# A change to a kernel

A Trainium2 kernel in raw Bass. Each change is traced through the code before it is run; then its result is given, and at the end why.

## The inputs

From the reference program:

~~~python
kernel_name = 'mk_gnn_preln_d2_gnn_r8_59b4fa'
~~~

The reference program's inputs, by name, type and shape:

~~~text
x: float32 [6250, 128]
src: int32 [106250]
dst: int32 [106250]
edge_type_16: int32 [106250]
L0_gnn_W1: float32 [128, 128]
L0_gnn_b1: float32 [128]
L0_gnn_W2: float32 [128, 128]
L0_gnn_b2: float32 [128]
L1_gnn_edge_emb_W: float32 [16, 32]
L1_gnn_msg_W: float32 [128, 160]
L1_gnn_msg_b: float32 [128]
L1_gnn_upd_W: float32 [128, 128]
L1_gnn_upd_b: float32 [128]
L1_gnn_ln_g: float32 [128]
L1_gnn_ln_b: float32 [128]
~~~

## The kernel

This version passes the check below. Parts that the changes do not touch are left out, as marked.

~~~python
import concourse.bass as bass
from concourse import mybir
from contextlib import ExitStack
from collections import namedtuple
P = 128
C = 8
GE = C * P
GROUPS_STEP = 4
STEPS_MAIN = 13
BLOCK_C = GROUPS_STEP * C
GROUPS = 2 * STEPS_MAIN * GROUPS_STEP
Early = namedtuple("Early", "start v blocks groups first")
def gnn_program(nc, N, x, src, dst, first_dst, etype_cols, etype, W1T, b1, W2T, b2, embT, msgWT, msg_b,
# ... lines 14 to 21 left out
    F = x.shape[1]
    TILES = x.shape[0] // P
    SPILL = 3
    BUCKETS = TILES + SPILL
# ... lines 26 to 38 stand in the diff
    UNITS = []
    while sum(map(len, UNITS)) < BUCKETS:
        at = sum(map(len, UNITS))
        UNITS.append(range(at, at + (7 if len(UNITS) < 4 else 6)))
    U, J = len(UNITS), 7
    assert sum(map(len, UNITS)) == BUCKETS and U % 2 == 0
# ... lines 45 to 52 left out
    K3 = 3
    ctx = ExitStack()
    with ctx:
        def sb(name, shape, dt=fp32):
            return ctx.enter_context(nc.sbuf_tensor(name, shape, dt))
# ... lines 58 to 61 left out
        tab = [nc.dram_tensor(f"table{k}", (TILES * P, F if k == 2 else K3 * F), fp32 if k == 2 else bf16,
                              kind="Internal").ap() for k in range(LAYERS)]
        tab_v = [t.rearrange("(t p) f -> p t f", p=P) for t in tab]
# ... lines 65 to 72 stand in the diff
        dst_all = sb("dst_all", [P, GROUPS * C], i32)
        base_all = sb("base_all", [P, GROUPS], i32)
        rel = sb("rel", [P, GROUPS * C])
        far = sb("far", [P, GROUPS * C])
        tile_no = sb("tile_no", [P, BLOCK_COLS, 2], fp16)
# ... lines 78 to 89 stand in the diff
        far_w = sb("far_w", [P, C])
        fb_idx_cols = sb("fb_idx_cols", [P, C], i32)
        columns = sb("columns", [P, P])
        columns_b = sb("columns_b", [P, P], bf16)
        columns1_b = sb("columns1_b", [P, WIN_B], bf16)
        columns1 = sb("columns1", [P, WIN_B])
# ... lines 96 to 113 left out
        b2_all = sb("b2_all", [P, F])
        msg_all = sb("msg_all", [P, F])
# ... lines 116 to 123 stand in the diff
                  for r in rows]
# ... lines 125 to 130 stand in the diff
        x_or_cnt = sb("x_or_cnt", [P, COLS])
        cnt = x_or_cnt[:, :]
        xres = x_or_cnt[:, 0:TILES * F].rearrange("p (t f) -> p t f", f=F)
        htab = sb("htab", [P, TILES, K3 * F], bf16)
# ... lines 135 to 161 left out
        picked = [take([P, J, K3 * F], bf16, 2) for _ in range(2)]
        BC = BLOCK_C
# ... lines 164 to 174 left out
        dst_hot_f = [take([P, J, WIN_B]) for _ in range(2)]
        messages = [take([P, J, F]) for _ in range(2)]
# ... lines 177 to 188 left out
        BC, T = BLOCK_C, TILES
# ... lines 190 to 212 left out
        tile_row = sb("tile_row", [P, TP], fp16)
        digit_mask = sb("digit_mask", [DIGIT, DIGIT, DIGIT], bf16)
# ... lines 215 to 221 stand in the diff
        table_ps = banks[:, 3, 64:64 + 2 * BUCKETS]
        code_T_ps = banks[0:BUCKETS, 3, 256:512]
        pick_ps = [banks[:, 4 + k, 0:K3 * F] for k in range(4)]
        type_ps = banks[:, 2:4, :].rearrange("p b (c f) -> p (b c) f", f=F)
        message_ps = [banks[:, 4 + 2 * s:6 + 2 * s, :].rearrange("p b (t f) -> p (b t) f", f=F) for s in range(2)]
        post_ps = [banks[:, 4 + k, :].rearrange("p (t f) -> p t f", f=F) for k in range(4)]
# ... lines 228 to 245 left out
        far_swapped = sem("far_swapped")
# ... lines 247 to 257 left out
        block_added = sem("block_added")
        group_counted = sem("group_counted")
        block_counted_in = sem("block_counted_in")
        src_loaded = sems("src_loaded", U)
# ... lines 262 to 266 left out
        pick_read = sem("pick_read")
# ... lines 268 to 280 left out
        code_T_stored = sem("code_T_stored")
# ... lines 282 to 339 left out
        MARGIN = 40
# ... lines 341 to 360 left out
        class Count:
# ... lines 362 to 371 left out
            def here(self, times=1):
                return self(times, times)
            def before(self, times=1):
                return self(times, 0)
# ... lines 376 to 385 left out
        part = lambda k: slice(k * F, (k + 1) * F)
# ... lines 387 to 401 left out
        def early_units(layer):
            half = node_of(FIRST[layer])
            ready = []
            for v in range(NV):
                begin, end = tiles_of(v)[0] * P, (tiles_of(v)[-1] + 1) * P + MARGIN
                if end <= half:
                    blocks = [b for b in range(NB[layer]) if node_of(b * GROUPS_STEP) >= end]
                    ready += [(b * U + 1, v, b, 0) for b in blocks[:1]]
                elif begin >= half + MARGIN:
                    groups = [k for k in range(NG[layer]) if node_of(FIRST[layer] + k) >= end]
# ... lines 412 to 428 left out
        EARLY = (None, early_units(1), early_units(2))
# ... lines 430 to 444 left out
        def at_least(layer):
            low = [0] * GROUPS
            for e in EARLY[layer]:
                end = (tiles_of(e.v)[-1] + 1) * P
# ... lines 449 to 455 left out
        def at_most(layer):
            begin = min([tiles_of(e.v)[0] * P for e in EARLY[layer] if e.groups] + [COLS])
# ... lines 458 to 473 left out
        def _(sp):
            sp.dma_start(src_all[:, :], src).then_inc(edges_in, 16)
            sp.dma_start(dst_all[:, :], dst).then_inc(edges_in, 16)
            sp.dma_start(base_all[:, :], first_dst.partition_broadcast(P)).then_inc(edges_in, 16)
            sp.dma_start(far[:, 0:BLOCK_COLS].bitcast(i32), etype_cols[:, 0:BLOCK_COLS]).then_inc(edges_in, 16)
# ... lines 479 to 491 left out
            def store_codes(b, n):
                sp.wait_ge(code_T_ready, n)
                for k, to in enumerate((src_tab, type_tab)):
                    sp.dma_start(to[bass.ds(b, 1), :, :].rearrange("a t s -> (a t) s"), code_T[:, k * P:(k + 1) * P])\
                        .then_inc(code_T_stored, 16)
# ... lines 497 to 543 left out
            def load_unit(layer, b, u):
                slots = len(UNITS[u]) * P
                for k, (tab_, to) in enumerate(((src_tab, src_in), (type_tab, btypes_in))):
                    if k == 0 or layer == 2:
                        sp.dma_start(to[u % 2][:, 0:slots],
                                     tab_[bass.ds(b, 1), UNITS[u][0]:UNITS[u][-1] + 1, :].rearrange("a t s -> a (t s)")
                                     .broadcast_to([P, slots])).then_inc(src_loaded[u], 16)
# ... lines 551 to 553 left out
            for layer in range(LAYERS):
                def step(b, first):
                    c = Count(sp, layer, b, first)
                    for u in range(U):
                        if layer == 1:
                            early_stores(b * U + u)
                        elif layer == 2:
# ... lines 561 to 566 stand in the diff
                            load_unit(layer, b, u)
                        if layer == 2 and u % 2 == 0:
                            gi = u // 2
                            if gi > 1 or not first:
                                sp.wait_ge(types_hot_ready[(gi + 2) % 4], b if gi < 2 else b + 1)
# ... lines 572 to 578 stand in the diff
                    for u in range(2):
                        sp.wait_ge(src_hot_ready, (OFF[layer] + NB[layer]) * U + u - 1)
# ... lines 581 to 589 left out
                if layer == 1:
# ... lines 591 to 611 left out
                    sp.wait_ge(pick_done, BUCKETS * (OFF[1] + NB[1]))
# ... lines 613 to 625 left out
            with sp.If(sp.value_load(flag[0:1, 0:1], min_val=0, max_val=P) > 0):
                sp.wait_ge(block_added, OFF[2] + NB[2])
# ... lines 628 to 643 left out
                load_h2(i)
            for i in range(NE[2], NV):
# ... lines 646 to 652 stand in the diff
                nc.gpsimd.iota(to, pattern, base=base, channel_multiplier=mult,
                               allow_small_or_imprecise_dtypes=True).then_inc(consts, 1)
            iota(columns[:, :], [[1, P]], 0, 0)
            iota(columns_b[:, :], [[1, P]], 0, 0)
            iota(columns1_b[:, :], [[1, WIN_B]], 1, 0)
            iota(columns1[:, :], [[1, WIN_B]], 1, 0)
# ... lines 659 to 702 left out
            for i in range(STEPS):
                for h in range(2):
                    pool.wait_ge(rest_h[h], i + 1)
                    nc.gpsimd.tensor_copy(htab[:, tiles(i, h), part(1)], rslot[h]).then_inc(second_h[h], 1)
# ... lines 707 to 713 left out
            for layer in range(LAYERS):
# ... lines 715 to 750 left out
                if layer == 1:
                    for i in range(NE[1], NV):
# ... lines 753 to 756 left out
                        nc.gpsimd.tensor_tensor(h2_e[i % 2][:, 0:n, :], h_of(i)[:, 0:n, :], all_tiles(upd_all, v),
                                                ALU.add).then_inc(h2_made, 1)
                        nc.gpsimd.tensor_tensor(xres[:, in_unit(v), :], xres[:, in_unit(v), :], all_tiles(b_all, v),
                                                ALU.add).then_inc(x_biased, 1)
# ... lines 761 to 763 left out
        def _(act):
# ... lines 765 to 775 left out
            def first_parts(i, h, layer, what, value):
                what.then_inc(h_ready[h], 1)
                act.wait_ge(h_ready[h], i * 2 + (layer * 2 * STEPS + 1))
                nc.scalar.activation(htab[:, tiles(i, h), part(0)], value[h], ACT.Copy).then_inc(h_ready[h], 1)
# ... lines 780 to 785 stand in the diff
                        if v >= SLOTS:
                            act.wait_ge(rest_made, v - SLOTS + 1)
# ... lines 788 to 829 left out
            def source_first(i):
# ... lines 831 to 834 left out
                nc.scalar.activation(parts_of(i)[:, :, part(0)], o_of(i)[:, 0:n, :], ACT.Copy).then_inc(first_part, 1)
            def source_second(i):
                n = len(tiles_of(ORDER[1][i]))
                act.wait_ge(rest_made, NV + i + 1)
                nc.scalar.activation(parts_of(i)[:, :, part(1)], r_of(i)[:, 0:n, :], ACT.Copy).then_inc(second_part, 1)
# ... lines 840 to 852 left out
            def sources_again():
                for i, e in enumerate(EARLY[1]):
# ... lines 855 to 866 left out
                    nc.scalar.activation(parts_e[0][:, 0:n, part(0)], o_e[0][:, 0:n, :], ACT.Copy).then_inc(again, 1)
                    act.wait_ge(again, first + 19)
                    nc.scalar.activation(parts_e[0][:, 0:n, part(1)], r_e[0][:, 0:n, :], ACT.Copy).then_inc(again, 1)
# ... lines 870 to 923 left out
            for layer in range(LAYERS):
# ... lines 925 to 931 stand in the diff
                        elif layer == 2:
                            early_last(b * U + u)
                        if layer < 2:
                            for j, t in enumerate(UNITS[u]):
                                act.wait_ge(pick_done, c.bucket(t))
                                nc.scalar.activation(picked[u % 2][:, j, :], pick_ps[t % 4], ACT.Copy)\
# ... lines 938 to 968 left out
        def _(pe):
            def mm(to, left, right, start=True, stop=True):
                return nc.tensor.matmul(to, left, right, start=start, stop=stop)
# ... lines 972 to 1010 left out
            def block_count(b):
                pe.wait_ge(spread_ready, b + 1)
                if b > 0:
                    pe.wait_ge(block_counted_in, b)
                mm(bcnt_ps, ones[0:DIGIT, :], spread.rearrange("p a b -> p (a b)")).then_inc(block_counted, 1)
            def pick(layer, c, u, j):
                t, slots = UNITS[u][j], slice(j * P, (j + 1) * P)
                left = src_hot[u % 2][:, slots]
                tile = t if t < TILES else bass.ds(c.first_tile + (t - TILES), 1)
                if layer < 2:
                    return mm(pick_ps[t % 4], left, htab[:, tile, :])
                to = message_ps[u % 2][:, j, :]
# ... lines 1023 to 1036 stand in the diff
                    last = mm(ps[:, j, :], agg[:, nodes_of(t)], (None, w2, wu)[layer][:, :])
                return last
# ... lines 1039 to 1046 left out
            def early_products(at):
                for i, e in enumerate(EARLY[1]):
                    if at == e.start:
                        if e.blocks:
                            pe.wait_ge(block_added, OFF[1] + e.blocks)
                        if e.groups:
                            pe.wait_ge(group_added, GOFF[1] + e.groups)
# ... lines 1054 to 1067 left out
            mm(setup_ps[:, 0:F], emb[:, :, :].rearrange("e k t -> e (k t)"), wt[:, :]).then_inc(setup_done, 1)
# ... lines 1069 to 1072 left out
            for layer in range(LAYERS):
                def unit(c, u):
                    if u < U:
# ... lines 1076 to 1083 stand in the diff
                                pe.wait_ge(messages_ready, c.unit(u - 2, since=2))
                            for j in range(len(UNITS[u])):
                                last = pick(layer, c, u, j)
                            last.then_inc(unit_picked, 1)
# ... lines 1088 to 1094 stand in the diff
                        if u < U and j < len(UNITS[u]):
                            t = UNITS[u][j]
                            if t >= 4 or not c.none:
                                pe.wait_ge(pick_read, c.bucket(t - 4))
                            pick(layer, c, u, j).then_inc(pick_done, 1)
# ... lines 1100 to 1106 stand in the diff
                    c = Count(pe, layer, b, first)
                    c.first_tile = pe.value_load(first_tile[0:1, bass.ds(b * GROUPS_STEP, 1)], min_val=0,
                                                 max_val=TILES - SPILL)
                    for u in range(U):
                        k = group_at(layer, b * U + u)
# ... lines 1112 to 1114 left out
                        if layer == 2 and u in GROUP_HOT:
                            gt = GROUP_HOT.index(u)
                            pe.wait_ge(types_hot_ready[gt], b + 1)
                            if gt > 0 or not first:
                                pe.wait_ge(pre_ready[(gt - 1) % 4], b if gt == 0 else b + 1)
# ... lines 1120 to 1132 stand in the diff
                        this = Group(layer, k)
                        pe.wait_ge(hot_ready[this.ring], this.done)
# ... lines 1135 to 1147 left out
                        if layer == 2 and unit_at(k) is not None:
                            i, half = unit_at(k)
                            if EARLY[2][i].blocks:
                                pe.wait_ge(block_added, OFF[2] + EARLY[2][i].blocks)
# ... lines 1152 to 1164 left out
                if layer == 0:
                    pe.wait_ge(far_ready, 1)
                    mm(setup_ps[0:1, F:F + 1], far_one[:, 0:1], ones[:, 0:1]).then_inc(setup_done, 1)
# ... lines 1168 to 1218 left out
                for v in range(NV):
# ... lines 1220 to 1225 left out
                    if v == 1:
                        pe.wait_ge(count_rows_in, 32)
                        mm(degree_ps, count_rows[:, :], ident[0:TILES, 0:TILES]).then_inc(degree_done, 1)
        @block.vector
        def _(dve):
            steps = Steps(dve)
            V = nc.vector
            def chained(*instructions):
                for make in instructions:
                    steps.done(make())
                    steps.wait()
# ... lines 1237 to 1242 left out
            def mean_and_var():
# ... lines 1244 to 1252 left out
                V.scalar_tensor_tensor(out=var[:, :], in0=var[:, :], scalar=1.0 / F, in1=std[:, :],
                                       op0=ALU.mult, op1=ALU.add).then_inc(stats_ready, 1)
            def make_norm(k):
                dve.wait_ge(std_ready, k + 1)
                chained(lambda: V.reciprocal(rstd[k][:, :], std[:, :]))
                V.scalar_tensor_tensor(out=nmr[k][:, :], in0=mean[:, :], scalar=-1.0, in1=rstd[k][:, :],
                                       op0=ALU.mult, op1=ALU.mult).then_inc(norm_ready, 1)
            def rests(i, layer, value, first=False):
                for h in range(2):
# ... lines 1262 to 1264 left out
                    V.tensor_tensor(rslot[h], value[h], htab[:, tiles(i, h), part(0)], ALU.subtract).then_inc(rest_h[h], 1)
# ... lines 1266 to 1270 left out
            def split_over_partitions(value, p0, p1, p2, f0, f1, mask, to):
                chained(lambda: V.tensor_copy(p0, value),
# ... lines 1273 to 1276 left out
                        lambda: V.scalar_tensor_tensor(out=f1, in0=p1, scalar=mask[:, 1:2], in1=f0,
                                                       op0=ALU.mult, op1=ALU.add))
                return V.scalar_tensor_tensor(out=to, in0=p2, scalar=mask[:, 2:3], in1=f1, op0=ALU.mult, op1=ALU.add)
            per_group = lambda a: a[:, :].rearrange("p (g c) -> p g c", c=C)
            spare_rows = rows[0][:, :, :].rearrange("p c f -> p (c f)").bitcast(fp32)
            int_a, int_b = (spare_rows[:, k * BLOCK_COLS:(k + 1) * BLOCK_COLS].bitcast(i32) for k in range(2))
# ... lines 1283 to 1288 stand in the diff
                steps.done(V.memset(tile_ext[:, :, 0:2], 0.0))
                chained(lambda: V.tensor_single_scalar(int_a, block_src, 7, op=ALU.arith_shift_right),
                        lambda: V.tensor_copy(tile_no[:, :, :], int_a.unsqueeze(2).broadcast_to([P, BLOCK_COLS, 2])))
                steps.done(V.memset(scan_mask[:, :, 0:1], 0.0))
            def edge_codes(k):
# ... lines 1294 to 1302 left out
                elif k == 3:
                    chained(lambda: V.tensor_single_scalar(float_c, block_rel, 0.0, op=ALU.is_ge),
                            lambda: V.scalar_tensor_tensor(out=float_c, in0=block_rel, scalar=float(WIN_B - 1), in1=float_c,
                                                           op0=ALU.is_le, op1=ALU.mult))
                elif k == 4:
                    chained(lambda: V.scalar_tensor_tensor(out=codes[:, 1, :], in0=block_rel, scalar=1.0, in1=float_c,
                                                           op0=ALU.add, op1=ALU.mult),
# ... lines 1310 to 1323 stand in the diff
            twos = lambda a: a.rearrange("p i (k two) -> p i k two", two=2)
            def of_pairs(to, numbers, pairs, op):
                n, size = to.shape[1], to.shape[2]
                return V.tensor_tensor(twos(to), twos(numbers), pairs.unsqueeze(2).broadcast_to([P, n, size // 2, 2]), op)
            by_tile = lambda row: row.unsqueeze(1).broadcast_to([P, T, BC])
            every = lambda row, n: row[:, :].unsqueeze(1).broadcast_to([P, n, row.shape[1]])
            def sort_tiles(b):
                of_pairs(tile_by_col, every(tile_row, BC), tile_no[:, b * BC:(b + 1) * BC, :], ALU.is_equal).then_inc(in_tile_ready, 1)
# ... lines 1332 to 1346 left out
            def sort_ranks(b):
                left = T
                while left > 13:
                    half = left // 2
                    steps.wait()
                    steps.done(V.tensor_tensor(in_ranks[:, 0:half, :], in_ranks[:, 0:half, :], in_ranks[:, left - half:left, :], ALU.add))
                    left -= half
                steps.wait()
                chained(lambda: V.tensor_reduce(out=rank1[:, b * BC:(b + 1) * BC],
# ... lines 1356 to 1362 stand in the diff
                        lambda: V.scalar_tensor_tensor(out=placed, in0=above, scalar=0.0, in1=spill, op0=ALU.is_ge, op1=ALU.mult),
                        lambda: V.scalar_tensor_tensor(out=placed, in0=above, scalar=float(SPILL - 1), in1=placed,
                                                       op0=ALU.is_le, op1=ALU.mult),
                        lambda: V.tensor_tensor(placed, placed, near, ALU.add),
                        lambda: V.scalar_tensor_tensor(out=above, in0=here, scalar=1.0, in1=placed, op0=ALU.add, op1=ALU.mult),
# ... lines 1368 to 1385 left out
            def sort_codes(b, k, own=None):
                rank = rank1[:, bass.ds(b * BC, BC)]
                near, beyond, spill, slot = (sort_small[:, i, :] for i in range(4))
# ... lines 1389 to 1424 left out
            def sort_turned(b, n, stored_before):
                dve.wait_ge(code_T_done, n)
                if stored_before is not None:
                    dve.wait_ge(code_T_stored, stored_before)
                V.tensor_copy(code_T, code_T_ps).then_inc(code_T_ready, 1)
            def types_of_rows(k):
# ... lines 1431 to 1441 left out
                else:
                    split_over_partitions(product, type_p[:, 0, :], type_p[:, 1, :], type_p[:, 2, :], type_f[:, 0, :],
                                          type_f[:, 1, :], masks, type_rows[:, :]).then_inc(type_rows_ready, 1)
# ... lines 1445 to 1536 left out
            def source_biased(i):
# ... lines 1538 to 1542 left out
                V.tensor_tensor(h2_e[i % 2][:, 0:n, :], h_e[i % 2][:, 0:n, :], all_of(upd_all, v), ALU.add).then_inc(h2_made, 1)
                V.tensor_tensor(xres[:, in_unit(v), :], xres[:, in_unit(v), :], all_of(b_all, v), ALU.add).then_inc(x_biased, 1)
# ... lines 1545 to 1576 left out
            def rows_again():
                for i, e in enumerate(EARLY[1]):
# ... lines 1579 to 1601 left out
                    V.tensor_tensor(h2_e[0][:, 0:n, :], h_e[0][:, 0:n, :], all_of(upd_all, e.v), ALU.add).then_inc(again, 1)
                    dve.wait_ge(again, first + 12)
                    V.tensor_tensor(xres[:, own, :], xres[:, own, :], all_of(b_all, e.v), ALU.add).then_inc(again, 1)
                    dve.wait_ge(again, first + 18)
                    V.tensor_tensor(r_e[0][:, 0:n, :], o_e[0][:, 0:n, :], parts_e[0][:, 0:n, part(0)], ALU.subtract).then_inc(again, 1)
# ... lines 1607 to 1614 left out
            def last_scaled(i):
# ... lines 1616 to 1618 left out
                V.tensor_tensor(z_e[i % 3][:, 0:n, :], z_e[i % 3][:, 0:n, :], all_of(g_all, v), ALU.mult).then_inc(z_scaled, 1)
# ... lines 1620 to 1629 left out
            def last_again():
                for i, e in enumerate(EARLY[2]):
# ... lines 1632 to 1652 left out
                    V.tensor_tensor(z[:, 0:n, :], z[:, 0:n, :], all_of(g_all, e.v), ALU.mult).then_inc(again, 1)
# ... lines 1654 to 1656 left out
            for layer in range(LAYERS):
                def window_add(at, size, ps, cps, groups, blocks, added, counted):
                    base = dve.value_load(base_all[0:1, bass.ds(at, 1)], min_val=0, max_val=N)
                    window = bass.ds(base, size)
                    if groups:
                        dve.wait_ge(group_added, groups)
                    if blocks:
                        dve.wait_ge(block_added, blocks)
                    V.tensor_tensor(agg[:, window], agg[:, window], ps, ALU.add).then_inc(added, 1)
                    if layer == 0:
                        if groups:
                            dve.wait_ge(group_counted, groups)
                        if blocks:
                            dve.wait_ge(block_counted_in, blocks)
                        V.tensor_tensor(cnt[:, window], cnt[:, window], cps, ALU.add).then_inc(counted, 1)
# ... lines 1672 to 1681 left out
                def last_adds(b):
                    k = group_at(layer, (b + 1) * U - 1)
                    blocks = OFF[layer] + b
                    if k is not None:
                        group_add(k, blocks)
                    dve.wait_ge(unit_summed, (blocks + 1) * U)
# ... lines 1688 to 1694 stand in the diff
                    def source_hot(u):
                        dve.wait_ge(src_loaded[u], c.here(16) if layer < 2 else c(32, 32 - 16 * OFF[2]))
# ... lines 1697 to 1737 left out
                    def group_rows(gi):
# ... lines 1739 to 1741 left out
                        V.tensor_tensor(rows_f[gi % 2], type_ps, rows_f[gi % 2], ALU.add).then_inc(pre_ready[gi], 1)
                    source_hot(0)
                    for u in range(U):
# ... lines 1745 to 1751 left out
                            last_adds(b - 1)
                        if hot_next is not None and u == 0 and layer < 2:
# ... lines 1754 to 1785 stand in the diff
                        done = group_at(layer, b * U + u - 1) if u > 0 else None
                        if done is not None:
                            if done == 0:
                                dve.wait_ge(sums_cleared, cleared_at)
                            group_add(done, OFF[layer] + b)
# ... lines 1791 to 1795 left out
                if layer == 0:
                    mask = region_b[:, 0:GROUPS * C]
                    spare = region_b[:, GROUPS * C:GROUPS * C + B * BC]
# ... lines 1799 to 1808 left out
                    chained(lambda: V.scalar_tensor_tensor(out=far[:, at], in0=rank1[:, at], scalar=float(2 * P),
# ... lines 1810 to 1816 left out
                            lambda: V.scalar_tensor_tensor(out=spare, in0=rank1[:, at], scalar=float(P), in1=spare,
                                                           op0=ALU.is_gt, op1=ALU.mult),
                            lambda: V.tensor_tensor(far[:, at], far[:, at], spare, ALU.max),
                            lambda: V.scalar_tensor_tensor(out=mask, in0=dst_all[:, :], scalar=1.0, in1=far[:, :],
# ... lines 1821 to 1846 stand in the diff
                    base, low, high = (mask[:, k * GROUPS:(k + 1) * GROUPS] for k in range(3))
                    chained(lambda: V.tensor_copy(base, base_all[:, :]),
# ... lines 1849 to 1854 left out
                    V.tensor_single_scalar(far_one[:, :], far_max[:, 0:1], 0.0, op=ALU.is_ge).then_inc(far_ready, 1)
                last_adds(NB[layer] - 1)
                dve.wait_ge(block_added, OFF[layer] + NB[layer])
                dve.wait_ge(block_counted_in, NB[0])
                if layer == 0:
                    dve.wait_ge(setup_done, 2)
                    V.tensor_copy(flag[0:1, 0:1], setup_ps[0:1, F:F + 1]).then_inc(far_known, 1)
                    dve.wait_ge(far_known, 1)
# ... lines 1863 to 1871 stand in the diff
                            dve.wait_ge(fb_types_in, g * 16 + 16)
                            make_types_hot(0).then_inc(fb_types_hot, 1)
                        dve.wait_ge(fb_gathered, g * (16 * C) + 16 * C * (layer * GROUPS + 1))
                        if layer == 2:
                            dve.wait_ge(fb_types_done, g + 1)
                            V.tensor_tensor(rows_f[0], type_ps, rows_f[0], ALU.add).then_inc(fb_pre, 1)
                        V.tensor_copy(far_w[:, :], far[:, bass.ds(g * C, C)]).then_inc(fb_added, 1)
                        def fb_window(w, first):
# ... lines 1880 to 1883 left out
                            V.tensor_single_scalar(far_w[:, :], far_w[:, :], float(-P), op=ALU.add).then_inc(fb_added, 1)
                            dve.wait_ge(fb_summed, at)
                            window = bass.ds(w * P, P)
                            V.tensor_tensor(agg[:, window], agg[:, window], sum_ps[0], ALU.add).then_inc(fb_added, 1)
                            if layer == 0:
                                V.tensor_tensor(cnt[:, window], cnt[:, window], cnt_ps[0], ALU.add).then_inc(fb_added, 1)
# ... lines 1890 to 1906 left out
                def unit_rest(v):
# ... lines 1908 to 1911 left out
                    V.tensor_tensor(r_u[v % SLOTS][:, 0:n, :], h_u[v % SLOTS][:, 0:n, :], htab[:, in_unit(v), part(0)],
                                    ALU.subtract).then_inc(rest_made, 1)
                def unit_second(v):
                    dve.wait_ge(rest_made, v + 1)
                    V.tensor_copy(htab[:, in_unit(v), part(1)], r_u[v % SLOTS][:, 0:len(tiles_of(v)), :]).then_inc(second_part, 1)
                def unit_third(v):
                    dve.wait_ge(second_part, v + 1)
                    V.tensor_tensor(htab[:, in_unit(v), part(2)], r_u[v % SLOTS][:, 0:len(tiles_of(v)), :],
                                    htab[:, in_unit(v), part(1)], ALU.subtract).then_inc(parts_ready[UNITS_POST[v][1]], 1)
# ... lines 1921 to 1958 left out
def kernel(**inputs):
# ... lines 1960 to 1964 left out
    N, F = a["x"].shape
# ... lines 1966 to 1975 left out
    blocks = GROUPS // 2
# ... lines 1977 to 1997 left out
~~~

## The check

Each version is built for the chip and then run in the instruction-level simulator with its race detector on. The run must end, and the outputs must be finite and agree with the reference within bounds. A version can fail by a data race, a semaphore race, a deadlock, NaN or inf, wrong values, a read of memory that it has not written, or a refusal by the build. The simulator fills memory that was never written with NaN and refuses most reads of bytes that still belong to an earlier tile. The race detector takes semaphore waits and drains, with what follows from them, as order. Queue order serves between TensorE's matmuls and transposes, except in the row-tile case below; on another engine it does not order a compute instruction's write after an earlier compute instruction's read, whatever the distance. It also counts as data races, when nothing orders them, two engines on one PSUM bank and 32-partition quadrant, reads included; two matmuls from different row tiles of one tiling mode into one bank and quadrant; and two Pool instructions in which different Q7 cores both read or both write the same 16 partitions, the cores being counted from each operand's start partition. A wait on an engine's compute instruction covers its earlier compute instructions. Most reads of SBUF or PSUM bytes last written under another tensor's name are refused, padding included.

## Change 1, to the kernel above

~~~diff
--- before.py
+++ after.py
@@ -26,13 +26,15 @@
     ETD, TYPES = embT.shape
     LAYERS = 3
     B = STEPS_MAIN
-    NB = (B + 1, B + 1, B)
-    OFF = (0, B + 1, 2 * (B + 1))
+    NB = (B + 1, B + 2, B)
+    OFF = (0, NB[0], NB[0] + NB[1])
+    SORTED = max(NB)
+    EXTRA = SORTED - B
     FIRST = tuple(n * GROUPS_STEP for n in NB)
     NG = tuple(GROUPS - f for f in FIRST)
     GOFF = (0, NG[0], NG[0] + NG[1])
     FIRST_GROUP = B * GROUPS_STEP
-    BLOCK_COLS = (B + 1) * BLOCK_C
+    BLOCK_COLS = SORTED * BLOCK_C
     WIN_G, WIN_B = P, 2 * P
     WINDOWS = TILES + 1
     COLS = WINDOWS * P + P
@@ -65,8 +67,8 @@
         parts_tab = nc.dram_tensor("parts_tab", (P, TILES, K3 * F), bf16, kind="Internal").ap()
         h2_tab = nc.dram_tensor("h2_tab", (P, TILES, F), fp32, kind="Internal").ap()
         count_tab = nc.dram_tensor("count_tab", (TILES, P), fp32, kind="Internal").ap()
-        src_tab = nc.dram_tensor("src_tab", (B + 1, BUCKETS, P), bf16, kind="Internal").ap()
-        type_tab = nc.dram_tensor("type_tab", (B + 1, BUCKETS, P), bf16, kind="Internal").ap()
+        src_tab = nc.dram_tensor("src_tab", (SORTED, BUCKETS, P), bf16, kind="Internal").ap()
+        type_tab = nc.dram_tensor("type_tab", (SORTED, BUCKETS, P), bf16, kind="Internal").ap()
         x_v = x.rearrange("(t p) f -> p t f", p=P)
         out_v = out.rearrange("(t p) f -> p t f", p=P)
         src_all = sb("src_all", [P, GROUPS * C], i32)
@@ -78,12 +80,12 @@
         codes = sb("codes", [P, 2, BLOCK_COLS], fp16)
         first_tile = sb("first_tile", [P, GROUPS], i32)
         rank1 = sb("rank1", [P, BLOCK_COLS])
-        slot_dst = sb("slot_dst", [P, (B + 1) * BUCKETS])
+        slot_dst = sb("slot_dst", [P, SORTED * BUCKETS])
         slot_dst2 = [sb(f"slot_dst2{k}", [P, BUCKETS, 2], bf16) for k in range(2)]
         rel_pairs = sb("rel_pairs", [P, (GROUPS - FIRST_GROUP) * C, 2], bf16)
-        rel_last = sb("rel_last", [P, BLOCK_C])
-        far_block = sb("far_block", [P, BLOCK_C])
-        far_group = sb("far_group", [P, BLOCK_C])
+        rel_last = sb("rel_last", [P, EXTRA * BLOCK_C])
+        far_block = sb("far_block", [P, EXTRA * BLOCK_C])
+        far_group = sb("far_group", [P, EXTRA * BLOCK_C])
         far_max = sb("far_max", [P, 2])
         far_one = sb("far_one", [P, 1])
         flag = sb("flag", [1, 1], i32)
@@ -116,8 +118,6 @@
         upd_all = sb("upd_all", [P, F])
         g_all = sb("g_all", [P, F])
         b_all = sb("b_all", [P, F])
-        type_f = sb("type_f", [P, 3, F])
-        type_p = sb("type_p", [P, K3, F], bf16)
         type_rows = sb("type_rows", [P, F], bf16)
         rows = [sb(f"rows{s}", [P, C, K3 * F], bf16) for s in range(2)]
         rows_f = [r[:, :, :].rearrange("p c f -> p (c f)")[:, 0:2 * GE].bitcast(fp32).rearrange("p (c f) -> p c f", f=F)
@@ -125,6 +125,8 @@
         hot = [sb(f"hot{s}", [P, C, P]) for s in range(2)]
         hot_b = [h[:, :, :].rearrange("p c f -> p (c f)").bitcast(bf16)[:, 0:GE].rearrange("p (c f) -> p c f", f=P)
                  for h in hot]
+        type_f = hot[0][:, C // 2:C // 2 + 3, :]
+        type_p = hot[1][:, C // 2:C, :].rearrange("p c f -> p (c f)").bitcast(bf16)[:, 0:K3 * F].rearrange("p (k f) -> p k f", f=F)
         src_in = [sb(f"src_in{s}", [P, J * P], bf16) for s in range(2)]
         src_hot = [sb(f"src_hot{s}", [P, J * P], bf16) for s in range(2)]
         agg = sb("agg", [P, COLS])
@@ -215,7 +217,7 @@
         banks = ctx.enter_context(nc.psum_tensor("banks", [P, 8, 512], fp32))
         sum_ps = [banks[:, 0, 2 * s * P:(2 * s + 1) * P] for s in range(2)]
         cnt_ps = [banks[:, 0, (2 * s + 1) * P:(2 * s + 2) * P] for s in range(2)]
-        bsum_ps = banks[:, 1, 0:WIN_B]
+        bsum_ps = [banks[:, 1, k * WIN_B:(k + 1) * WIN_B] for k in range(2)]
         bcnt_ps = banks[:, 2, 0:WIN_B]
         digits_ps = banks[0:DIGIT, 2, WIN_B:WIN_B + DIGIT]
         before_ps = banks[:, 2, 384:384 + TP]
@@ -561,6 +563,8 @@
                             early_out(b * U + u)
                         if layer == 0:
                             sp.wait_ge(code_T_stored, c(32, 32))
+                        elif layer == 1 and b >= NB[0] and u == 0:
+                            sp.wait_ge(code_T_stored, 32 * (b + 1))
                         if u >= 2 or not first or layer == 0:
                             if not (c.none and u < 2):
                                 sp.wait_ge(src_hot_ready, c.unit(u - 2))
@@ -572,7 +576,7 @@
                             load_types(types_in[gi % 2], b * GROUPS_STEP + (FIRST_GROUP + gi), types_loaded[gi])
                         if layer == 1 and first and u == U - 1:
                             sp.dma_start(xres, x_v).then_inc(x_in, 16)
-                        if layer == 0 and u == U - 1 and b < B:
+                        if layer == 0 and u == U - 1 and b + 1 < SORTED:
                             store_codes(b + 1, b + 2)
                 unrolled(NB[layer], step)
                 if layer < 2:
@@ -646,7 +650,7 @@
                 store_out(i)
             for k in range(3):
                 sp.wait_ge(out_stored[k], 16 * len(range(k, NV, 3)))
-            sp.wait_ge(code_T_stored, 32 * (B + 1))
+            sp.wait_ge(code_T_stored, 32 * SORTED)
         @block.gpsimd
         def _(pool):
             def iota(to, pattern, base, mult):
@@ -780,6 +784,7 @@
             x_tiles = lambda j, t: xres[:, t, :]
             def make_rows():
                 act.wait_ge(rinv_ready, 1)
+                act.wait_ge(code_T_stored, 32 * SORTED)
                 for v in range(NV + 1):
                     if v < NV:
                         act.wait_ge(products_done, v + 1)
@@ -925,7 +930,7 @@
                 def step(b, first):
                     c = Count(act, layer, b, first)
                     for u in range(U):
-                        if layer == 0 and u == 3 and b + 2 <= B:
+                        if layer == 0 and u == 3 and b + 2 < SORTED:
                             tile_rows(b + 3)
                         if layer == 1:
                             early_sources(b * U + u)
@@ -1023,14 +1028,14 @@
                 for k in range(K3):
                     mm(to, left, htab[:, tile, part(k)], k == 0, False)
                 return mm(to, btypes_hot[u % 2][:, slots], type_rows[:, :], False, True)
-            def slot_sum(layer, u, j):
+            def slot_sum(layer, c, u, j):
                 t = UNITS[u][j]
                 begin, end = t == 0, t == BUCKETS - 1
                 if layer == 2:
-                    return mm(bsum_ps, messages[u % 2][:, j, :], dst_hot_f[u % 2][:, j, :], begin, end)
+                    return mm(bsum_ps[c.K % 2], messages[u % 2][:, j, :], dst_hot_f[u % 2][:, j, :], begin, end)
                 right = dst_hot[u % 2][:, j, :]
                 for k in range(K3):
-                    last = mm(bsum_ps, picked[u % 2][:, j, part(k)], right, begin and k == 0, end and k == K3 - 1)
+                    last = mm(bsum_ps[c.K % 2], picked[u % 2][:, j, part(k)], right, begin and k == 0, end and k == K3 - 1)
                 return last
             def unit_products(layer, i, ps):
                 for j, t in enumerate(tiles_of(ORDER[layer][i])):
@@ -1076,8 +1081,8 @@
                         pe.wait_ge(src_hot_ready, c.unit(u))
                     if u > 0:
                         pe.wait_ge(dst_hot_ready, c.unit(u - 1))
-                    if u == 1 and not c.none:
-                        pe.wait_ge(block_added, c.before())
+                    if u == 1 and c.K > 1:
+                        pe.wait_ge(block_added, c.K - 1)
                     if layer == 2:
                         if u < U:
                             if not (c.first and u < 2):
@@ -1088,7 +1093,7 @@
                         if u > 0:
                             pe.wait_ge(messages_ready, c.unit(u - 1, since=2))
                             for j in range(len(UNITS[u - 1])):
-                                last = slot_sum(layer, u - 1, j)
+                                last = slot_sum(layer, c, u - 1, j)
                             last.then_inc(unit_summed, 1)
                         return
                     for j in range(J):
@@ -1100,7 +1105,7 @@
                         if u > 0 and j < len(UNITS[u - 1]):
                             t = UNITS[u - 1][j]
                             pe.wait_ge(pick_read, c.bucket(t))
-                            last = slot_sum(layer, u - 1, j)
+                            last = slot_sum(layer, c, u - 1, j)
                     if u > 0:
                         last.then_inc(unit_summed, 1)
                 def step(b, first):
@@ -1120,13 +1125,13 @@
                             type_rows_of_group(gt % 2).then_inc(types_done[gt], 1)
                         if layer == 0 and u == 1:
                             block_digits(b)
-                        if layer == 0 and u == 2 and b + 2 <= B:
+                        if layer == 0 and u == 2 and b + 2 < SORTED:
                             sort_before(b + 3)
-                        if layer == 0 and u == 3 and b < B:
+                        if layer == 0 and u == 3 and b + 1 < SORTED:
                             sort_table(b + 2)
                         if layer == 0 and u == 4:
                             block_count(b)
-                        if layer == 0 and u == 5 and b < B:
+                        if layer == 0 and u == 5 and b + 1 < SORTED:
                             sort_turn(b + 2)
                         if k is None:
                             continue
@@ -1283,6 +1288,11 @@
             float_c = spare_rows[:, 2 * BLOCK_COLS:3 * BLOCK_COLS]
             types_i = far[:, 0:BLOCK_COLS].bitcast(i32)
             block_src, block_rel = src_all[:, 0:BLOCK_COLS], rel[:, 0:BLOCK_COLS]
+            extra = slice(B * BC, SORTED * BC)
+            by_block = lambda a: a.rearrange("p (n c) -> p n c", c=BC)
+            first_of_block = lambda a: a[:, FIRST_GROUP:FIRST_GROUP + EXTRA * GROUPS_STEP]\
+                .rearrange("p (n g) -> p n g", g=GROUPS_STEP)[:, :, 0:1].broadcast_to([P, EXTRA, BC])
+            block_src, block_rel = src_all[:, 0:BLOCK_COLS], rel[:, 0:BLOCK_COLS]
             def edge_tiles():
                 dve.wait_ge(edges_in, EDGE_LOADS)
                 steps.done(V.memset(scan_mask, 1.0))
@@ -1310,14 +1320,14 @@
                             lambda: V.tensor_single_scalar(first_tile[:, :], base_all[:, :], 7, op=ALU.arith_shift_right),
                             lambda: V.tensor_single_scalar(first_tile[:, :], first_tile[:, :], TILES - SPILL, op=ALU.min))
                 elif k == 5:
-                    chained(lambda: V.tensor_tensor(float_c[:, 0:BC], dst_all[:, B * BC:(B + 1) * BC],
-                                                base_all[:, FIRST_GROUP:FIRST_GROUP + 1].broadcast_to([P, BC]), ALU.subtract),
-                        lambda: V.tensor_copy(rel_last[:, :], float_c[:, 0:BC]),
-                        lambda: V.tensor_single_scalar(float_c[:, 0:BC], rel_last[:, :], 0.0, op=ALU.is_ge),
-                        lambda: V.scalar_tensor_tensor(out=float_c[:, 0:BC], in0=rel_last[:, :], scalar=float(WIN_B - 1),
-                                                       in1=float_c[:, 0:BC], op0=ALU.is_le, op1=ALU.mult),
-                        lambda: V.scalar_tensor_tensor(out=codes[:, 1, B * BC:], in0=rel_last[:, :], scalar=1.0,
-                                                       in1=float_c[:, 0:BC], op0=ALU.add, op1=ALU.mult))
+                    chained(lambda: V.tensor_tensor(by_block(float_c[:, 0:EXTRA * BC]), by_block(dst_all[:, extra]),
+                                                first_of_block(base_all), ALU.subtract),
+                        lambda: V.tensor_copy(rel_last[:, :], float_c[:, 0:EXTRA * BC]),
+                        lambda: V.tensor_single_scalar(float_c[:, 0:EXTRA * BC], rel_last[:, :], 0.0, op=ALU.is_ge),
+                        lambda: V.scalar_tensor_tensor(out=float_c[:, 0:EXTRA * BC], in0=rel_last[:, :], scalar=float(WIN_B - 1),
+                                                       in1=float_c[:, 0:EXTRA * BC], op0=ALU.is_le, op1=ALU.mult),
+                        lambda: V.scalar_tensor_tensor(out=codes[:, 1, extra], in0=rel_last[:, :], scalar=1.0,
+                                                       in1=float_c[:, 0:EXTRA * BC], op0=ALU.add, op1=ALU.mult))
                 else:
                     V.tensor_copy(rel_pairs[:, :, :], rel[:, FIRST_GROUP * C:].unsqueeze(2)
                                   .broadcast_to([P, (GROUPS - FIRST_GROUP) * C, 2])).then_inc(edges_read, 1)
@@ -1356,7 +1366,7 @@
                                                 in_=in_ranks[:, 0:left, :].rearrange("p t c -> p c t"), axis=AX.X, op=ALU.add))
             def digits_of(b):
                 near, placed, spill, above = (sort_small[:, i, :] for i in range(4))
-                here = rel_last[:, :] if b == B else rel[:, b * BC:(b + 1) * BC]
+                here = rel_last[:, (b - B) * BC:(b - B + 1) * BC] if b >= B else rel[:, b * BC:(b + 1) * BC]
                 first = first_tile[:, b * GROUPS_STEP:b * GROUPS_STEP + 1]
                 chained(lambda: V.tensor_tensor(above, tile_no[:, b * BC:(b + 1) * BC, 0], first.broadcast_to([P, BC]),
                                                 ALU.subtract),
@@ -1688,7 +1698,7 @@
                     if layer == 0:
                         dve.wait_ge(block_counted, blocks + 1)
                     groups = GOFF[layer] + sum(at < (b + 1) * U for at in PLACES[layer])
-                    window_add(b * GROUPS_STEP, WIN_B, bsum_ps, bcnt_ps, groups, blocks, block_added, block_counted_in)
+                    window_add(b * GROUPS_STEP, WIN_B, bsum_ps[blocks % 2], bcnt_ps, groups, blocks, block_added, block_counted_in)
                 cleared_at = 2 if layer == 0 else 2 + layer * (2 * STEPS + 1)
                 def main(b, first):
                     c = Count(dve, layer, b, first)
@@ -1754,32 +1764,32 @@
                             group_hot(hot_next)
                         if layer == 0:
                             if u == 0:
-                                if b < B:
+                                if b + 1 < SORTED:
                                     own = sort_codes(b + 1, 0)
                                 make_digit_hot(b)
-                            elif u == 1 and b < B:
+                            elif u == 1 and b + 1 < SORTED:
                                 sort_codes(b + 1, 1, own)
-                                if b + 2 <= B:
+                                if b + 2 < SORTED:
                                     sort_tiles(b + 2)
-                            elif u == 2 and b < B:
+                            elif u == 2 and b + 1 < SORTED:
                                 sort_hot()
                             elif u == 3:
-                                if b + 2 <= B:
+                                if b + 2 < SORTED:
                                     sort_first(b + 3)
                                 make_spread(b)
-                                if b < B:
+                                if b + 1 < NB[0]:
                                     digits_of(b + 1)
-                            elif u == 4 and b + 2 <= B:
+                            elif u == 4 and b + 2 < SORTED:
                                 sort_scan(b + 3, (0, 1))
-                            elif u == 5 and b < B:
+                            elif u == 5 and b + 1 < SORTED:
                                 sort_slots(b + 1, b + 2)
-                                if b + 2 <= B:
+                                if b + 2 < SORTED:
                                     sort_scan(b + 3, (2, 3))
-                            elif u == 6 and b < B:
+                            elif u == 6 and b + 1 < SORTED:
                                 sort_turned(b + 1, b + 2, c(32, 32))
-                                if b + 2 <= B:
+                                if b + 2 < SORTED:
                                     sort_own()
-                            elif u == 7 and b + 2 <= B:
+                            elif u == 7 and b + 2 < SORTED:
                                 sort_ranks(b + 2)
                         if layer == 2 and u in GROUP_HOT:
                             group_rows(GROUP_HOT.index(u))
@@ -1821,26 +1831,25 @@
                                                            op0=ALU.add, op1=ALU.mult),
                             lambda: V.tensor_single_scalar(far[:, :], mask, -1.0, op=ALU.add),
                             lambda: V.reduce_max(far_max[:, 0:1], far[:, :], axis=AX.X))
-                    last = slice(B * BC, (B + 1) * BC)
-                    own, beyond = mask[:, 0:BC], spare[:, 0:BC]
-                    chained(lambda: V.tensor_copy(far_group[:, :], far[:, last]),
+                    own, beyond = mask[:, 0:EXTRA * BC], spare[:, 0:EXTRA * BC]
+                    now = (NB[0] - B) * BC
+                    chained(lambda: V.tensor_copy(far_group[:, :], far[:, extra]),
                             lambda: V.tensor_single_scalar(own, rel_last[:, :], 0.0, op=ALU.is_lt),
                             lambda: V.scalar_tensor_tensor(out=far_block[:, :], in0=rel_last[:, :], scalar=float(WIN_B - 1), in1=own,
                                                            op0=ALU.is_gt, op1=ALU.max),
-                            lambda: V.scalar_tensor_tensor(out=far_block[:, :], in0=rank1[:, last], scalar=float(2 * P),
+                            lambda: V.scalar_tensor_tensor(out=far_block[:, :], in0=rank1[:, extra], scalar=float(2 * P),
                                                            in1=far_block[:, :], op0=ALU.is_gt, op1=ALU.max),
-                            lambda: V.tensor_tensor(own, tile_no[:, last, 0], first_tile[:, FIRST_GROUP:FIRST_GROUP + 1]
-                                                    .broadcast_to([P, BC]), ALU.subtract),
+                            lambda: V.tensor_tensor(by_block(own), by_block(tile_no[:, extra, 0]), first_of_block(first_tile), ALU.subtract),
                             lambda: V.tensor_single_scalar(beyond, own, 0.0, op=ALU.is_lt),
                             lambda: V.scalar_tensor_tensor(out=beyond, in0=own, scalar=float(SPILL - 1), in1=beyond,
                                                            op0=ALU.is_gt, op1=ALU.max),
-                            lambda: V.scalar_tensor_tensor(out=beyond, in0=rank1[:, last], scalar=float(P), in1=beyond,
+                            lambda: V.scalar_tensor_tensor(out=beyond, in0=rank1[:, extra], scalar=float(P), in1=beyond,
                                                            op0=ALU.is_gt, op1=ALU.mult),
                             lambda: V.tensor_tensor(far_block[:, :], far_block[:, :], beyond, ALU.max),
-                            lambda: V.scalar_tensor_tensor(out=own, in0=dst_all[:, last], scalar=1.0, in1=far_block[:, :],
+                            lambda: V.scalar_tensor_tensor(out=own, in0=dst_all[:, extra], scalar=1.0, in1=far_block[:, :],
                                                            op0=ALU.add, op1=ALU.mult),
                             lambda: V.tensor_single_scalar(far_block[:, :], own, -1.0, op=ALU.add),
-                            lambda: V.tensor_copy(far[:, last], far_block[:, :]),
+                            lambda: V.tensor_copy(far[:, B * BC:B * BC + now], far_block[:, 0:now]),
                             lambda: V.reduce_max(far_max[:, 1:2], far_block[:, :], axis=AX.X),
                             lambda: V.tensor_tensor(far_max[:, 0:1], far_max[:, 0:1], far_max[:, 1:2], ALU.max))
                     dve.wait_ge(limits_made, 1)
@@ -1863,9 +1872,12 @@
                     far_n = dve.value_load(flag[0:1, 0:1], min_val=0, max_val=P)
                 with dve.If(far_n > 0):
                     ADDS = 3 * WINDOWS + 1
-                    if layer == 2:
-                        V.tensor_copy(far[:, B * BC:(B + 1) * BC], far_group[:, :]).then_inc(far_swapped, 1)
+                    if layer == 1:
+                        V.tensor_copy(far[:, NB[0] * BC:NB[1] * BC], far_block[:, now:(NB[1] - B) * BC]).then_inc(far_swapped, 1)
                         dve.wait_ge(far_swapped, 1)
+                    elif layer == 2:
+                        V.tensor_copy(far[:, extra], far_group[:, :]).then_inc(far_swapped, 1)
+                        dve.wait_ge(far_swapped, 2)
                     def fb_group(g, first):
                         V.tensor_copy(fb_idx_cols[:, :], src_all[:, bass.ds(g * C, C)]).then_inc(fb_idx, 1)
                         if layer == 2:
~~~

### Trace

1. Hunks in order.
- NB=(14,15,13), OFF=(0,14,29), SORTED=15, EXTRA=2, BLOCK_COLS=480.
- `src_tab`/`type_tab` have 15 rows; `slot_dst`, `rel_last`, `far_block` and `far_group` widen.
- `type_f`/`type_p` become views of `hot[0]`/`hot[1]`.
- `bsum_ps` becomes two halves of PSUM bank 1.
- SP: a `code_T_stored` wait in layer 1, 15 code stores, and a final wait of 32*SORTED.
- Act: `make_rows` waits for 32*SORTED, and the `tile_rows` bound changes.
- PE: `slot_sum` takes `c` and uses `bsum_ps[c.K % 2]`; the wait becomes `block_added, c.K - 1`; sort bounds change.
- DVE: edge codes for two blocks, `digits_of`, `window_add` on `bsum_ps[blocks % 2]`, sort bounds, far masks for two blocks, and far swaps in layers 1 and 2.

2. Does every sorted block get one chain? Block n=b+1 is sorted during layer 0's b, for b=0..13, so n=1..14. At b=0, `sort_codes(1)`, `sort_table(2)`, `sort_turn(2)`, `sort_turned(1, 2, ..)` and `store_codes(1, 2)` run. At b=13 the guards `b + 1 < SORTED` read 14<15, so block 14 runs with count 15. The look-ahead guards `b + 2 < SORTED` stop after b=12 with argument 15, on act, PE and DVE alike. The four engines agree.

3. Are the store counts right? Each store adds 2*16=32 to `code_T_stored`. Fifteen stores give 480. Layer 1 at b=14, u=0 waits 32*15=480, and the final wait is 480. Block 13 waits for 448 in layer 0 already. SP issues store 14 at the end of layer 0, before layer 1. No cycle is seen, and the row index 14 fits a 15-row table.

4. Do the two-block views have legal shapes? `base_all[:, 52:60]` becomes [P,2,4], then `[:, :, 0:1]` broadcasts to [P,2,32]. `by_block(dst_all[:, 416:480])` is [P,2,32], and `float_c[:, 0:64]` has the same form. `codes[:, 1, 416:480]` is 64 wide. `spare_rows` needs 3*480=1440 fp32 out of 8*384 bf16, which is 1536 fp32. `rel_last[:, (b - B) * BC:...]` at b=13 is columns 0:32. `digits_of` stops at block 13, as NB[0]=14 requires. All fit.

5. Are the far swaps right? In layer 0, `far[:, 416:448]` gets `far_block[:, 0:32]`, while block 14's four groups (56..59) keep the group limits. Layer 1 starts groups at 60, and `far[:, 448:480]` takes `far_block[:, 32:64]`. Layer 2 starts groups at 52, and both stretches take `far_group`, with `far_swapped` going 1 then 2. One flag serves all layers, and `far_max` covers both limits. `now` is set in the layer 0 trip of the same function. This closes.

6. Do `type_f` and `type_p` collide with `hot`? `hot_b` covers 1024 bf16 = 2048 bytes, which is fp32 rows 0..3. `type_f` takes rows 4..6; `type_p` takes 384 bf16 from row 4. Layers using `hot_b` miss both. The full fp32 use and the place where `types_of_rows` is called are left out, so overlap in time cannot be tested. The space freed is 1536+768=2304 bytes, more than the printed growth, so no total is needed.

7. Who may still read `code_T` after layer 0? SP's last store now has no load of layer 0 behind it. Previously the last store was waited for at b=13 by `sp.wait_ge(code_T_stored, c(32, 32))`, ahead of the loads that feed `source_hot`. Act's new wait of 480 covers `make_rows`. DVE's end of layer 0 writes `mask = region_b[:, 0:GROUPS * C]` with no new wait, and where `code_T` lies is left out. This stays open.

8. Are the two halves of `bsum_ps` safe? Both are in bank 1: columns 0:256 and 256:512, each 1 KiB of the 2 KiB bank, on all 128 partitions. The matmul of block K writes `bsum_ps[c.K % 2]`; DVE reads `bsum_ps[blocks % 2]` in `window_add`, with `blocks = OFF[layer] + b`. The definition of `c.K` is left out; its pairing with `blocks % 2` fits the block's global number.

9. Values first. Block 0 uses half 0, block 1 half 1, block 2 half 0. At block 2, u=1, PE waits `block_added` >= 1, so block 0's sum has been read before half 0 is overwritten. `start` at t=0 clears written-bits for the whole bank, but block 1's matmuls are all earlier in PE order and complete, so no open accumulation is lost. The data does not overlap.

10. Bank access is another matter. At block 1, u=1, `c.K > 1` is false and nothing waits for `block_added`; PE writes bank 1, half 1. DVE's `last_adds(0)`, issued during main(1), waits `unit_summed` >= U and then reads bank 1, half 0. PE has signalled that count before its block 1 sums, so nothing printed keeps PE from going on. At a middle block K=7 the wait asks for 6 additions, while the read for block 6 is the seventh. At the last block, K=41, it asks for 40, leaving block 40's read open. The Trainium skill (PSUM page) says a TensorE write and a VectorE read in one bank and quadrant collide even at disjoint columns. The old `c.before()` by its role waited for the preceding block's addition; the new wait is one short.

11. Could another wait restore the order? At u=1 PE also waits `dst_hot_ready, c.unit(0)`. If `last_adds(b - 1)` stands ahead of unit 0's dst hot on DVE, that wait covers the read. The lines issuing dst hot are left out. `pick_read` is raised by act's copies, and `src_hot_ready` for unit 1 may also precede the add. The printed `source_hot(0)` does precede it. Loosening the `block_added` wait has a purpose only if the add can come later than those signals, which points to real overlap.

12. Other places: the end of each layer, `dve.wait_ge(block_added, OFF[layer] + NB[layer])`, gives 14, 29 and 42, which match the counts. Early-unit waits use NB and OFF symbolically. The duplicate `block_src` line is harmless.

13. Weighing: the sort, counters and far limits close. The strongest fault is the PE write and DVE read in bank 1 without a printed order, first met at block 1 of layer 0; finite and correct values would not excuse it under the detector. Second, only possible, is the late `code_T` store against region reuse, also a data race. A pass would need `last_adds` to precede the dst-hot signal in the unseen lines. The forecast is a data race on the PSUM bank.

Verdict before the run: it fails with a data race (chance of passing: 34 in 100).

### Result

The version failed with a data race.

~~~text
PsumBankConflict: PSUM bank conflict (core 0): PE WRITE(banks) and the earlier DVE READ(banks) both use PSUM bank 1, partitions 0-31, and nothing orders them: the earlier instruction is DVE instruction #243 and engine PE is only synchronized with DVE instructions through #242.
Prior Instruction I-31791 : DVE TensorTensor out=[dt.float32@agg_set:R[DVE_tmp_31794][[6528, 128], [1, 256]]] in=[dt.float32@agg_set:R[DVE_tmp_31794][[6528, 128], [1, 256]], dt.float32@banks_set+512:[[4096, 128], [1, 256]]] op=AluOpType.add  update:S[block_added]++1
Current Instruction I-10518 :  PE Matmult wait:S[pick_read]>=53 out=[dt.float32@banks_set+768:[[4096, 128], [1, 256]]] in=[dt.bfloat16@region_a_set:[[12600, 128], [1, 256]], dt.bfloat16@region_a_set+3584:[[12600, 128], [1, 128]]] start_tensor_calc=True stop_tensor_calc=False tile_size=(128, 128) tile_position=(0, 0) 
~~~

## Trying a fix

Step 10 found it: `pick_read` >= 53 marks block 1's first sum, writing `banks` at +768 while DVE #243 reads +512; PE is ordered only through #242. The repair must await the immediately preceding block's addition; separate halves still share bank 1, and no printed bank stands free.

~~~diff
--- before.py
+++ after.py
@@ -1082,6 +1082,6 @@
                     if u > 0:
                         pe.wait_ge(dst_hot_ready, c.unit(u - 1))
-                    if u == 1 and c.K > 1:
-                        pe.wait_ge(block_added, c.K - 1)
+                    if u == 1 and not c.none:
+                        pe.wait_ge(block_added, c.before())
                     if layer == 2:
                         if u < U:
~~~

Each block's first sum now waits for the addition of the block before it, in all three layers, so no `bsum_ps` write can meet that read. The count is the one that the passing kernel waited for, and `last_adds(b - 1)` does not depend on block b's sums, so a deadlock is unlikely. The extra sorted block remains the main risk: its late `code_T` store or the `type_f` views may race with reuse in lines left out. Chance of passing: 77 in 100.

The patched version passed the check.

The run confirms the patch, though not on a chip: the wait cures the conflict by ordering each later block's sums after the preceding add. It gives up their overlap with that add, so the two halves no longer serve a purpose. "The count is the one that the passing kernel waited for" holds for the expression; `OFF[2]` rose from 28 to 29, likely raising layer 2's count by one. That the wait covers every later block in all three layers rests on `c.none` and on the body of `Count`, which are left out; the run shows only that no conflict was left. The extra sorted block stays.

## Why change 1 failed

The deciding rule is bank × quadrant, not address; it comes from the message and from the Trainium skill's PSUM page. Before the change, `pe.wait_ge(block_added, c.before())` protected these lines: the single accumulator's columns were reused, so the wait that kept its data also kept the two engines apart. If the accesses overlap on a chip, that page says, the collision is an error and colliding reads mostly return wrong data.

The trace in hindsight. The forecast was right, and step 10 decided it. Step 9 rightly kept the data apart from the bank: its values argument holds and does not help.

Recounts hold: 32·15 = 480, 14+15+13 = 42 blocks, last K 41, wait 40.

Step 8 rested on the left-out definition of `c.K`, and step 11 on the unseen place of the dst-hot signal plus a guess about purpose. The result settles step 11 at the matmul reported: no other wait covers the add there. Step 13 was too narrow in what a pass would need: `last_adds` ahead of unit 1's `src_hot_ready` signal on DVE would have served too, because PE also waits for that signal at u=1 before the sums. Steps 6 and 7 left the reuse of `hot` and `code_T` open. The patch touches neither, and the patched version passed, so the check found no fault there.

To carry over. When an accumulator is double-buffered and its wait loosened by one, check that the two buffers lie in different PSUM banks or quadrants, or that another wait still orders the engines, because unordered accesses by two engines to one bank and quadrant can collide even at disjoint columns.
